# A change to a kernel

A Trainium2 kernel in raw Bass. Each change is traced through the code before it is run; then its result is given, and at the end why.

## The inputs

From the reference program:

~~~python
kernel_name = 'mk_audio_tower_d1_tok_audfeat512_r4_99af03'
~~~

The reference program's inputs, by name, type and shape:

~~~text
x: float32 [8, 256, 128]
L0_tok_Wf: float32 [128, 128]
L0_tok_bf: float32 [128]
L0_tok_Wi: float32 [128, 128]
L0_tok_bi: float32 [128]
L0_tok_Wh: float32 [128, 128]
L0_tok_bh: float32 [128]
L0_attn_q_w: float32 [128, 128]
L0_attn_kv_w: float32 [256, 128]
L0_ffn_gate_w: float32 [128, 16]
L0_ffn_gate_b: float32 [16]
L0_ffn_shared_w1: float32 [128, 192]
L0_ffn_shared_b1: float32 [192]
L0_ffn_shared_w2: float32 [96, 128]
L0_ffn_shared_b2: float32 [128]
L0_ffn_shared_act: float32 [5]
L0_ffn_expert_w1: float32 [16, 128, 192]
L0_ffn_expert_b1: float32 [16, 192]
L0_ffn_expert_w2: float32 [16, 96, 128]
L0_ffn_expert_b2: float32 [16, 128]
L0_ffn_expert_act: float32 [16, 5]
~~~

## The kernel

This version passes the check below. Parts that the changes do not touch are left out, as marked.

~~~python
from contextlib import ExitStack
import numpy as np
import concourse.bass as bass
from concourse import mybir
F32 = mybir.dt.float32
F32R = mybir.dt.float32r
ALU = mybir.AluOpType
ACT = mybir.ActivationFunctionType
AX_X = mybir.AxisListType.X
P = 128
B, T, D = 8, 256, 128
N = T + 1
W = N + 1
UNITS = B // 2
H, DH = 8, 16
PAIRS = H // 2
E, I = 16, 96
NE = E + 1
NF = -(-NE * I // P)
CH = 5
SCORE_SCALE = float(D) ** -0.5
EPS = 1e-5
SET_EXP_LN = 6
SET_EXP_TANH = 0
STEP = 3
LAST = slice(2 * W - 2 - STEP * (P - 1), 2 * W - 1, STEP)
# ... lines 27 to 42 stand in the diff
    mx = lambda s: [("max", s, c, t) for c in range(2) for t in range(PAIRS)]
    mixed = [p for pair in zip(mx(1), st(0)) for p in pair]
    return (mx(0) + [("mlast", 0)] + mx(1)[:1] + [("plast", 0)] + mx(1)[1:2] + st(0)[:2] + mixed[4:] + [("mlast", 1)]
            + [("pv", 0), ("norm", 0), ("plast", 1)] + st(1) + [("pv", 1), ("norm", 1)])
def plan(f, a, t):
    LONG = 9
    attention = [("A", *p) for p in attention_pieces()] if a else []
    tokens = [("T", "token", k) for k in range(9)] if t else []
# ... lines 51 to 80 stand in the diff
        names = ("zf", "zi", "zh") if (piece, numbers) == ("token", [0]) else SLOTS_OF.get(piece, ())
        uses += [(n, *numbers) if piece != "token" else (n,) for n in names]
    return uses
STEPS = {-2: (0, 0, 1), -1: (0, 1, 1), 0: (1, 1, 1), 2: (1, 1, 0), 3: (1, 0, 0)}
LOOPED = UNITS - 2
PLANS = {i: plan(*stages) for i, stages in STEPS.items()}
USES = {i: {name: n for n, name in enumerate(slot_uses(p))} for i, p in PLANS.items()}
assert len(USES[0]) % NSLOT == 0
# ... lines 89 to 93 left out
class Step:
    def __init__(self, kind, i):
        self.kind, self.i = kind, i
        self.plan = PLANS[kind]
    def unit(self, stage):
        return self.i + {"F": 0, "A": 1, "T": 2}[stage]
    def use(self, name):
        n = BASE[self.kind] + USES[self.kind][name]
        before = n // NSLOT
        if self.kind == 0:
            before = self.i * (len(USES[0]) // NSLOT) + before
        return n % NSLOT, before
def build(nc, x_in, consts_in, sel_in, w1_in, w2_in, spill, out):
    ctx = ExitStack()
    with ctx:
        def sb(name, shape, dt=F32):
            return ctx.enter_context(nc.sbuf_tensor(name, shape, dt))
        def sem(name):
            return ctx.enter_context(nc.semaphore(name))
        cst = sb("cst", [P, NCONST])
        sel = sb("sel", [P, NF, P], F32R)
        w1h = sb("w1h", [P, 2, NF, P], F32R)
        w1l = sb("w1l", [P, 2, NF, P], F32R)
        w2 = sb("w2", [P, NF, P])
        fpar = sb("fpar", [P, 7, NF])
# ... lines 119 to 124 stand in the diff
        fexp = sb("fexp", [P, 2, T])
        zmin = sb("zmin", [P, 3, 2, T])
        zpos = sb("zpos", [P, 2, T])
        zabs = sb("zabs", [P, 2, 2, T])
# ... lines 129 to 132 left out
        rmax = sb("rmax", [P, 2, N])
        half = sb("half", [P, 2, T])
        gate = sb("gate", [P, 2, T])
# ... lines 136 to 140 left out
        qs = sb("qs", [KR + H, 2, PAIRS, W], F32R)
        ks = sb("ks", [KR + H, 2, PAIRS, 2, W], F32R)
        vpad = sb("vpad", [P, 2, 2, H, 32])
        vlast = sb("vlast", [P, 2, P])
        bq = sb("bq", [KR, 2, 4 * P + 8], F32R)
        bk = sb("bk", [KR + H, 2, 4 * P + 8], F32R)
        mx = sb("mx", [P, 2, 2, H])
        mxl = sb("mxl", [P, 2])
        pt = sb("pt", [P, 2, H, W])
        pl = sb("pl", [P, 2, W])
        rden = sb("rden", [P, W])
        h2n = sb("h2n", [P, 2, W])
        xn2 = sb("xn2", [P, 2, W])
        stat2 = sb("stat2", [P, 2, W])
        gl = sb("gl", [P, 4, CH, E])
        oh = sb("oh", [P, 2, CH, E])
        gm = sb("gm", [P, 8, CH])
        cw = sb("cw", [P, CH, NE])
        cw2 = sb("cw2", [P, CH, E])
        cwp = sb("cwp", [P, CH, P])
        xh = sb("xh", [P, 2, W], F32R)
        xl = sb("xl", [P, 2, W], F32R)
        cwt = sb("cwt", [P, 2, W], F32R)
        h2 = sb("h2", [P, 2, W])
        gbuf = sb("gbuf", [P, NB, 2, W])
        ubuf = sb("ubuf", [P, NB, 2, W])
        tbuf = sb("tbuf", [P, NB, 2, W])
        te = sb("te", [P, NTE, 2, W])
        yo = stat2
        osb = sb("osb", [P, CH, P])
# ... lines 171 to 177 stand in the diff
        ident = const("ident")
        par = const("par").rearrange("p (k c) -> p k c", c=NF)
        B1G, B1U, ALPHA, GSCALE, SHIFT, CLG, CLU = range(7)
# ... lines 181 to 189 stand in the diff
                 "h2n h2 xh xl cwl gtop gexp cwp cwt gclip uclip th gg te b2 ffn osb sum").split()
        S = {n: sem("r_" + n) for n in names}
        block = ctx.enter_context(nc.Block())
        def ge(eng, name, value):
            if not isinstance(value, int) or value > 0:
                eng.wait_ge(S[name] if isinstance(name, str) else name, value)
        def slot(st, name):
            return slot_mem[st.use(name)[0]]
        def take(eng, st, name):
            i, before = st.use(name)
            ge(eng, free[i], before)
        def filled(eng, st, name):
            i, before = st.use(name)
            eng.wait_ge(full[i], before + 1)
        def released(eng, st, name):
            i, before = st.use(name)
            eng.wait_ge(free[i], before + 1)
        def fill(instr, st, name):
            instr.then_inc(full[st.use(name)[0]], 1)
        def release(instr, st, name):
            instr.then_inc(free[st.use(name)[0]], 1)
        def run(eng, pieces, unrolled=False):
            def step(kind, i):
                st = Step(kind, i)
# ... lines 214 to 224 left out
            step(LOOPED, LOOPED)
            step(LOOPED + 1, LOOPED + 1)
        x_units = x_in.rearrange("p (u s t) -> u p s t", u=UNITS, s=2)
        out_units = out.rearrange("(s u) n c -> u s n c", s=2)
# ... lines 229 to 239 stand in the diff
            def token(st, u, k):
                if k == 1 and u + 1 < UNITS:
                    released(sp, st, ("zh",))
                    sp.dma_start(xt[:, :, :], x_units[u + 1]).then_inc(s_x, 16)
            def project(st, u):
                for k, name in enumerate(("q", "k")):
                    ge(sp, name + "h", u + 1)
# ... lines 247 to 252 stand in the diff
                    sp.dma_start(qs[32 * r:32 * r + 32, :, :, :].bitcast(F32),
                                 spill[u][src].rearrange("(t p) s n -> p s t n", p=32)).then_inc(S["stack"], 16)
                for r, src in enumerate((2, 2, 3)):
                    by_head = spill[u][src].rearrange("(t i p) s n -> i p s t n", i=2, p=16)
                    for i in range(2):
                        sp.dma_start(ks[32 * r + 16 * i:32 * r + 16 * i + 16, :, :, i, :].bitcast(F32), by_head[i])\
                          .then_inc(S["stack"], 16)
            def store(st, u):
                released(sp, st, ("out",))
                for s in range(2):
                    dst = out_units[u]
                    sp.dma_start(dst[s, 0:256, :].rearrange("(c p) n -> p c n", p=P), osb[:, 2 * s:2 * s + 2, :])\
                      .then_inc(s_out, 16)
                    sp.dma_start(dst[s, 256:257, :], osb[ROWS[s]:ROWS[s] + 1, 4, :]).then_inc(s_out, 16)
            run(sp, {"token": token, "project": project, "out": store}, unrolled=True)
            sp.wait_ge(s_out, 64 * UNITS + 1)
        @block.gpsimd
        def _(pool):
            pool.memset(one[:, :], 1.0).then_inc(s_init, 1)
# ... lines 272 to 286 stand in the diff
                    ge(pool, "zmin", u + 1)
                    g.tensor_tensor(dlog, zmin[:, 1, :, :], zmin[:, 0, :, :], ALU.subtract).then_inc(S["dlog"], 1)
                    ge(pool, "ef", u + 1)
                    ge(pool, "dlog", u + 1)
                    g.tensor_tensor(wlog, dlog, zmin[:, 2, :, :], ALU.add).then_inc(S["wlog"], 1)
                    g.tensor_scalar(half[:, :, :], zabs[:, 0, :, :], 1.0, 0.5, ALU.add, ALU.mult).then_inc(S["half"], 1)
                elif k == 4:
                    ge(pool, "rmax", 2 * u + 2)
                    ge(pool, "es", u)
                    g.tensor_tensor(earg[:, 0, :, :], rmax[:, :, 0:T], rmax[:, :, 1:N], ALU.subtract).then_inc(S["dec"], 1)
                    g.tensor_tensor(earg[:, 1, :, :], wlog, rmax[:, :, 1:N], ALU.subtract).then_inc(S["trm"], 1)
                    ge(pool, "drel", u + 1)
                    g.tensor_tensor(earg[:, 2, :, :], dlog, drel[:, :, :], ALU.subtract).then_inc(S["rar"], 1)
                    g.tensor_tensor(fexp[:, :, :], rmax[:, :, 1:N], drel[:, :, :], ALU.subtract).then_inc(S["fin"], 1)
                elif k == 6:
                    ge(pool, "rfac", u + 1)
                    ge(pool, "gfac", u + 1)
                    g.tensor_tensor(gate[:, :, :], gate[:, :, :], half[:, :, :], ALU.mult).then_inc(S["rg"], 1)
                    ge(pool, "er", u + 1)
                    g.tensor_tensor(earg[:, 2, :, :], earg[:, 2, :, :], half[:, :, :], ALU.mult).then_inc(S["rr"], 1)
                    ge(pool, "rr", u + 1)
                    ge(pool, "eq", u + 1)
                    g.tensor_tensor(earg[:, 2, :, :], earg[:, 2, :, :], drel[:, :, :], ALU.add).then_inc(S["den"], 1)
# ... lines 310 to 323 stand in the diff
            a = nc.scalar.activation
            def tables(number):
                nc.scalar.add_instruction(mybir.InstLoadActFuncSet(
                    name=nc.get_next_instruction_name(), act_func_set_id=number, ins=[], outs=[]))
            def token(st, u, k):
                flat = lambda ap: ap.rearrange("p s t -> p (s t)")
                btok = const("btok")
                if k == 0:
                    ge(act, "h1", u)
                    for j, name in enumerate(("zf", "zi", "zh")):
                        filled(act, st, (name,))
                        release(a(flat(zs[:, j, :, :]), slot(st, (name,))[:, 0, :], ACT.Identity, bias=btok[:, j:j + 1]),
                                st, (name,))
                elif k == 1:
                    released(act, st, ("zi",))
                    a(zabs[:, :, :, :], zs[:, 0:2, :, :], ACT.Abs).then_inc(S["zabs"], 1)
                elif k == 2:
                    ge(act, "zabs", u + 1)
                    a(zabs[:, 0, :, :], zabs[:, 0, :, :], ACT.Exp, scale=-1.0).then_inc(S["ef"], 1)
                    a(zabs[:, 1, :, :], zabs[:, 1, :, :], ACT.Tanh, scale=0.5).then_inc(S["ti"], 1)
                    ge(act, "zmin", u + 1)
                    a(gate[:, :, :], zmin[:, 2, :, :], ACT.Tanh, scale=0.5).then_inc(S["tm"], 1)
# ... lines 346 to 348 left out
                elif k == 5:
                    ge(act, "dec", u + 1)
                    ge(act, "trm", u + 1)
                    a(earg[:, 0:2, :, :], earg[:, 0:2, :, :], ACT.Exp).then_inc(S["ed"], 1)
                    ge(act, "rar", u + 1)
                    a(earg[:, 2, :, :], earg[:, 2, :, :], ACT.Exp).then_inc(S["er"], 1)
                    ge(act, "fin", u + 1)
                    a(drel[:, :, :], drel[:, :, :], ACT.Exp, scale=-1.0).then_inc(S["eq"], 1)
                    a(fexp[:, :, :], fexp[:, :, :], ACT.Exp).then_inc(S["efin"], 1)
            def center(st, u, which):
                stat = (stat1, stat2)[which - 1]
                filled(act, st, ("cent", which))
                release(a(stat[:, :, :], slot(st, ("cent", which))[:, :, 0:W], ACT.Square), st, ("cent", which))
            def variance(st, u, which):
                stat = (stat1, stat2)[which - 1]
                if which == 2 or st.kind == -2:
                    tables(SET_EXP_LN)
                filled(act, st, ("var", which))
# ... lines 367 to 372 stand in the diff
                filled(act, st, ("q",))
# ... lines 374 to 379 stand in the diff
                    filled(act, st, (f"v{s}",))
                    src = slot(st, (f"v{s}",))[:, 0, 0:256].rearrange("p (cj i x) -> p cj i x", i=2, x=DH)
                    for i in range(2):
                        a(dst[:, :, 48 * i:48 * i + DH], src[:, :, i, :], ACT.Copy).then_inc(S["vpad"], 1)
                if st.kind == -2:
                    act.wait_ge(s_w1, 16)
                    a(w1h[:, :, :, :].rearrange("p k c n -> p (k c n)"), w1_stage, ACT.Copy).then_inc(s_seta, 1)
                    act.wait_ge(s_sel, 16)
                    a(sel[:, :, :].rearrange("p c n -> p (c n)"), sel_stage, ACT.Copy).then_inc(s_seta, 1)
            def mlast(st, u, s):
                name = ("mlast", s)
                filled(act, st, name)
                a(qs[KR:KR + H, s, :, 0:256], slot(st, name)[KR:KR + H, 1:2, 0:256].to_broadcast([H, PAIRS, 256]),
                  ACT.Copy, scale=-1.0).then_inc(S["nm"], 1)
            def plast(st, u, s):
                name = ("plast", s)
                filled(act, st, name)
                release(a(pl[:, s, :], slot(st, name)[:, 0, 0:W], ACT.Exp, scale=SCORE_SCALE), st, name)
            def st_(st, u, s, c, t):
                name = ("st", s, c, t)
                if (c, t) == (0, 0):
                    if s:
                        filled(act, st, ("pv", 0))
                    elif st.kind == -1:
                        act.wait_ge(s_setd, SETUP)
                    else:
                        ge(act, "h2n", 2 * u)
                filled(act, st, name)
                release(a(pt[:, c, 2 * t:2 * t + 2, :], slot(st, name)[:, :, 0:W], ACT.Exp, scale=SCORE_SCALE), st, name)
            def split(st, u):
                released(act, st, ("xc", 2))
                if st.kind != -1:
                    filled(act, st, ("u", NF - 1))
                a(xh[:, :, :], xn2[:, :, :], ACT.Copy).then_inc(S["xh"], 1)
            def route(st, u, k):
                if k == ROUTE - 2:
                    ge(act, "gtop", u + 1)
                    a(gm[:, 5, :], gm[:, 4, :], ACT.Exp).then_inc(S["gexp"], 1)
            def cwt_(st, u):
                filled(act, st, ("cwt",))
                a(cwt[:, :, 0:256], slot(st, ("cwt",))[:, 0, :].rearrange("p (s t) -> p s t", s=2), ACT.Copy)
# ... lines 421 to 427 stand in the diff
                if c >= NB:
                    ge(act, "gg", NF * u + c + 1 - NB)
                release(a(gbuf[:, c % NB, :, :], slot(st, ("g", c))[:, :, 0:W], ACT.Identity, bias=par[:, B1G, c:c + 1]),
# ... lines 431 to 433 left out
            def up_half(st, u, c):
                filled(act, st, ("u", c))
                if c >= NB:
                    ge(act, "te", NF * u + c + 1 - NB)
                release(a(ubuf[:, c % NB, :, :], slot(st, ("u", c))[:, :, 0:W], ACT.Identity, bias=fpar[:, UB, c:c + 1]),
                        st, ("u", c))
                if c == NF - 1:
                    tanh(u, c)
            def tanh(u, c):
                ge(act, "gclip", NF * u + c + 1)
                if c >= NB:
                    ge(act, "te", NF * u + c + 1 - NB)
                a(tbuf[:, c % NB, :, :], gbuf[:, c % NB, :, :], ACT.Tanh, scale=fpar[:, HA, c:c + 1])\
                    .then_inc(S["th"], 1)
            def out_(st, u):
                filled(act, st, ("out",))
                ge(act, s_out, 64 * u + 1)
                for k in range(CH):
                    last = a(osb[:, k, :].rearrange("p (d h) -> p h d", h=H),
# ... lines 453 to 468 stand in the diff
        @block.vector
        def _(dve):
            v = nc.vector
            def token(st, u, k):
                if k == 1:
                    released(dve, st, ("zh",))
                    ge(dve, "wlog", u)
                    v.tensor_scalar(zmin[:, :, :, :], zs[:, :, :, :], 0.0, None, ALU.min).then_inc(S["zmin"], 1)
                    v.tensor_scalar(zpos[:, :, :], zs[:, 2, :, :], 0.0, 0.5, ALU.max, ALU.add).then_inc(S["zpos"], 1)
                elif k == 3:
                    ge(dve, "wlog", u + 1)
                    for s in range(2):
                        v.tensor_tensor_scan(rmax[:, s, 1:N], wlog[:, s, :], wlog[:, s, :], 0.0, ALU.max, ALU.max)\
                            .then_inc(S["rmax"], 1)
                elif k == 4:
                    ge(dve, "tm", u + 1)
                    ge(dve, "zpos", u + 1)
                    v.scalar_tensor_tensor(gate[:, :, :], gate[:, :, :], -0.5, zpos[:, :, :], ALU.mult, ALU.add)\
# ... lines 487 to 489 left out
                    v.scalar_tensor_tensor(half[:, :, :], zabs[:, 1, :, :], 1.0, half[:, :, :], ALU.add, ALU.mult)\
                        .then_inc(S["rfac"], 1)
                elif k == 7:
                    ge(dve, "rg", u + 1)
                    ge(dve, "ed", u + 1)
                    v.tensor_tensor(gate[:, :, :], gate[:, :, :], earg[:, 1, :, :], ALU.mult).then_inc(S["term"], 1)
# ... lines 496 to 498 left out
                    for s in range(2):
                        v.tensor_tensor_scan(state[:, s, :], earg[:, 0, s, :], gate[:, s, :], 0.5, ALU.mult, ALU.add)\
# ... lines 501 to 506 left out
                elif k == 9:
                    ge(dve, "es", u + 1)
                    ge(dve, "rec", 2 * u + 2)
                    ge(dve, "h2n", 2 * u)
                    v.tensor_tensor(h1[:, :, 1:N], earg[:, 2, :, :], state[:, :, :], ALU.mult).then_inc(S["h1"], 1)
            def scale(st, u, which):
                name = ("xc", which)
                ge(dve, f"rs{which}", u + 1)
                filled(dve, st, name)
# ... lines 516 to 521 stand in the diff
                    release(v.tensor_tensor(lo[:, :, :], slot(st, (name,))[:, :, 0:W], hi[:, :, :].bitcast(F32),
                                            ALU.subtract), st, (name,))
                for s in range(2):
                    name = (f"v{s}",)
                    filled(dve, st, name)
                    ge(dve, "vpad", 4 * u + 2 * s + 2)
                    release(v.tensor_tensor(vlast[:, s, :], slot(st, name)[:, 0, 256:384], const("mask8"), ALU.mult),
                            st, name)
                if st.kind == -2:
                    parameters()
            def last_position(u):
                ge(dve, "stack", 16 * NSTACK * (u + 1))
                for s in range(2):
                    dq = bq[:, s, :].rearrange("p (t x) -> p t x", x=130)[:, :, KR:KR + 2]
                    v.tensor_tensor(dq, qs[0:KR, s, :, 256:257].bitcast(F32).to_broadcast([KR, PAIRS, 2]),
                                    const("maskp")[0:KR, :].unsqueeze(1).to_broadcast([KR, PAIRS, 2]), ALU.mult)\
                        .then_inc(S["bq"], 1)
                    dk = bk[:, s, :].rearrange("p (t x) -> p t x", x=130)[:, :, 0:2]
                    v.tensor_copy(dk, ks[:, s, :, :, 256].bitcast(F32)).then_inc(S["bk"], 1)
            def max_(st, u, s, c, t):
# ... lines 542 to 544 left out
                filled(dve, st, name)
                release(v.tensor_reduce(mx[:, s, c, 2 * t:2 * t + 2], slot(st, name)[:, :, 0:N], AX_X, ALU.max), st, name)
            def mlast(st, u, s):
                name = ("mlast", s)
                filled(dve, st, name)
                ge(dve, "nm", 2 * u + s + 1)
                release(v.tensor_reduce(mxl[KR:KR + H, s:s + 1], slot(st, name)[KR:KR + H, 0, 0:N], AX_X, ALU.max), st, name)
                released(dve, st, name)
                v.tensor_scalar(qs[KR:KR + H, s, :, 256], mxl[KR:KR + H, s:s + 1].to_broadcast([H, PAIRS]), -1.0, None,
                                ALU.mult).then_inc(S["nml"], 1)
            def norm(st, u, s):
                name = ("pv", s)
                filled(dve, st, name)
                v.reciprocal(rden[:, :], slot(st, name)[:, 1, 0:W]).then_inc(S["rden"], 1)
                ge(dve, "rden", 2 * u + s + 1)
                release(v.tensor_tensor(rden[:, :], slot(st, name)[:, 0, 0:W], rden[:, :], ALU.mult), st, name)
                released(dve, st, name)
                v.tensor_tensor(h2n[:, s, 0:N], rden[:, 0:N], h1[:, s, 0:N], ALU.add).then_inc(S["h2n"], 1)
            def wide(ap):
                return ap.unsqueeze(2).to_broadcast([P, CH, E])
            def gate_(st, u):
                filled(dve, st, ("gate",))
                release(v.tensor_tensor(gl[:, 0, :, :],
                                        slot(st, ("gate",))[:, 0, 0:CH * E].rearrange("p (k e) -> p k e", e=E),
                                        const("gate_b").unsqueeze(1).to_broadcast([P, CH, E]), ALU.add), st, ("gate",))
            def route(st, u, k):
                after = lambda n: ge(dve, "cwl", u * SMALL + n)
                done = lambda ins: ins.then_inc(S["cwl"], 1)
                rank = const("rank").unsqueeze(1).to_broadcast([P, CH, E])
                if k in (0, 1, 2):
                    r, n = ((0, 0), (0, 3), (1, 6))[k]
                    if k == 0:
                        released(dve, st, ("gate",))
# ... lines 578 to 597 left out
                elif k == 4:
                    ge(dve, "gexp", u + 1)
                    done(v.tensor_scalar(gm[:, 6, :], gm[:, 5, :], 1.0, None, ALU.add))
# ... lines 601 to 604 left out
                    done(v.tensor_tensor(cw[:, :, 0:E], oh[:, 0, :, :], wide(gm[:, 7, :]), ALU.mult))
# ... lines 606 to 608 left out
                    done(v.tensor_tensor(cw[:, :, 0:E], cw[:, :, 0:E], cw2[:, :, :], ALU.add))
                    after(17)
                    done(v.tensor_copy(cwp[:, :, 0:NE].bitcast(F32R), cw[:, :, :]))
                    after(18)
                    done(v.tensor_tensor(cwp[:, :, 32:32 + NE], cw[:, :, :], cwp[:, :, 0:NE], ALU.subtract))
# ... lines 614 to 640 stand in the diff
                ins.then_inc(s_setd, 1)
                dve.wait_ge(s_setd, steps[0])
            def parameters():
                raw = par[:, CLG:CLU + 1, :].rearrange("p k c -> p (k c)")
                dve.wait_ge(s_seta, 3)
                then(v.scalar_tensor_tensor(clt[:, 0, :], raw, 0.0, clt[:, 2, :], ALU.max, ALU.add))
                cg, cu = clt[:, 0, 0:NF], clt[:, 0, NF:2 * NF]
                then(v.tensor_copy(fpar[:, GHI, :], cg))
                then(v.tensor_scalar(fpar[:, GLO, :], cg, -1.0, None, ALU.mult))
                then(v.tensor_tensor(fpar[:, UHI, :], par[:, SHIFT, :], cu, ALU.add))
                then(v.tensor_tensor(fpar[:, ULO, :], par[:, SHIFT, :], cu, ALU.subtract))
                then(v.tensor_tensor(fpar[:, UB, :], par[:, B1U, :], par[:, SHIFT, :], ALU.add))
                then(v.tensor_scalar(fpar[:, HA, :], par[:, ALPHA, :], 0.5, None, ALU.mult))
                then(v.tensor_scalar(fpar[:, WSC, :], par[:, GSCALE, :], 0.5, None, ALU.mult))
                dve.wait_ge(s_w2, 16)
                then(v.tensor_tensor(w2[:, :, :], w2[:, :, :], fpar[:, WSC, :].unsqueeze(2).to_broadcast([P, NF, P]),
                                     ALU.mult))
# ... lines 658 to 667 stand in the diff
                return nc.tensor.matmul(out_, lhsT, rhs, start=start, stop=stop, **k)
            def token(st, u, k):
                if k:
                    return
                pe.wait_ge(s_x, 16 * (u + 1))
                wtok = const("wtok").rearrange("p (k n) -> p k n", n=P)
                xall = xt[:, :, :].rearrange("p s t -> p (s t)")
                for j, name in enumerate(("zf", "zi", "zh")):
                    take(pe, st, (name,))
                    fill(mm(slot(st, (name,))[:, 0, :], wtok[:, j, :], xall), st, (name,))
            def centered(st, u, name, which):
                take(pe, st, name)
                ge(pe, ("h1", "h2n")[which - 1], (u + 1, 2 * u + 2)[which - 1])
                for s in range(2):
                    last = mm(slot(st, name)[:, s, 0:W], const("cmat"), (h1, h2n)[which - 1][:, s, :])
                fill(last, st, name)
            def center(st, u, which):
                centered(st, u, ("cent", which), which)
            def scale(st, u, which):
                centered(st, u, ("xc", which), which)
            def variance(st, u, which):
                name = ("var", which)
                take(pe, st, name)
                released(pe, st, ("cent", which))
                for s in range(2):
# ... lines 693 to 698 stand in the diff
                    for s in range(2):
                        last = mm(slot(st, (name,))[:, s, 0:W], const("w" + name), xn1[:, s, :])
                    fill(last, st, (name,))
                for s in range(2):
                    name = (f"v{s}",)
                    take(pe, st, name)
                    for c in range(2):
                        mm(slot(st, name)[:, 0, c * P:(c + 1) * P], xn1[:, s, c * P:(c + 1) * P], const("wv"))
                    fill(mm(slot(st, name)[:, 0, 256:384], xn1[:, s, 256:257].to_broadcast([P, P]), const("wv")), st, name)
            def max_(st, u, s, c, t):
# ... lines 709 to 714 stand in the diff
                fill(last, st, name)
            def mlast(st, u, s):
                name = ("mlast", s)
                take(pe, st, name)
                ge(pe, "bq", 2 * u + 2)
                for k in range(H):
                    t, i = divmod(k, 2)
                    mm(slot(st, name)[:, 0, 0:W], bq[:, s, t * P:(t + 1) * P], ks[0:KR, 1 - s, t, i, :],
                       start=(k == 0), stop=(k == H - 1))
                released(pe, st, ("max", s, 1, PAIRS - 1))
                for c in range(2):
                    last = mm(slot(st, name)[KR:KR + H, 1, c * P:(c + 1) * P], mx[:, s, c, :], ident)
                fill(last, st, name)
            def plast(st, u, s):
                name = ("plast", s)
                take(pe, st, name)
                ge(pe, "nm", 2 * u + s + 1)
                ge(pe, "nml", 2 * u + s + 1)
                ge(pe, "bk", 2 * u + 2)
                for t in range(PAIRS):
                    last = mm(slot(st, name)[:, 0, 0:W], bk[:, 1 - s, t * P:(t + 1) * P], qs[:, s, t, :],
                              start=(t == 0), stop=(t == PAIRS - 1))
                fill(last, st, name)
            def st_(st, u, s, c, t):
                name = ("st", s, c, t)
                take(pe, st, name)
                for i in range(2):
                    last = mm(slot(st, name)[:, i, 0:W], ks[:, 1 - s, t, i, c * P:(c + 1) * P], qs[:, s, t, :])
                fill(last, st, name)
            def pv(st, u, s):
# ... lines 745 to 751 left out
                ones32 = const("ones32")
                for c in range(2):
                    released(pe, st, ("st", s, c, PAIRS - 1))
                    for i in range(2):
                        for bank in range(2):
                            for t in range(PAIRS):
                                lhsT = ones32[:, 32 * i:32 * i + 32] if bank else vpad[:, 1 - s, c, 2 * t + i, :]
                                last = mm(o[32 * t:32 * t + 32, bank, 0:W], lhsT, pt[:, c, 2 * t + i, :],
                                          start=False, stop=(c == 1 and i == 1))
                fill(last, st, name)
            def gate_(st, u):
# ... lines 763 to 765 left out
                for k in range(CH):
# ... lines 767 to 769 left out
                    last = mm(slot(st, name)[:, 0, k * E:(k + 1) * E], lhsT, const("gate_w"))
                fill(last, st, name)
            def cwt_(st, u):
# ... lines 773 to 775 left out
                for k in range(CH):
                    last = nc.tensor.transpose(slot(st, name)[:, k // 4, (k % 4) * P:(k % 4 + 1) * P], cwp[:, k, :], ident)
                fill(last, st, name)
            def half_(st, u, c, k):
                name = ("gu"[k], c)
                if (c, k) == (0, 0):
                    ge(pe, "xl", u + 1)
                    if st.kind == 0:
                        pe.wait_ge(s_setd, SETUP)
                take(pe, st, name)
                for s in range(2):
                    o = slot(st, name)[:, s, 0:W]
                    mm(o, w1h[:, k, c, :], xh[:, s, :], stop=False)
                    mm(o, w1h[:, k, c, :], xl[:, s, :], start=False, stop=False)
                    last = mm(o, w1l[:, k, c, :], xh[:, s, :], start=False)
                fill(last, st, name)
            def gate_half(st, u, c):
                half_(st, u, c, 0)
            def up_half(st, u, c):
                half_(st, u, c, 1)
            def cw_(st, u, c):
                name = ("cw", c)
                take(pe, st, name)
                if c == 0:
                    pe.wait_ge(s_seta, 5)
                    ge(pe, "h2", u + 1)
# ... lines 802 to 826 stand in the diff
                     "u": up_half, "cw": cw_, "down": down, "out": out_})
def layout(inputs):
    f = lambda n: np.asarray(inputs[n])
    j = np.arange(P)
    perm = (j % DH) * H + j // DH
    x = f("x")[[0, 4, 1, 5, 2, 6, 3, 7]].transpose(2, 0, 1).reshape(P, B * T)
    feats = NF * P
    expert_of = np.minimum(np.arange(feats) // I, NE)
    def per_feature(shared, expert):
        v = np.concatenate([np.asarray(expert).reshape(E), np.asarray(shared).reshape(1), np.zeros(1, np.float32)])
        return v[expert_of].reshape(NF, P).T
    def features(a):
        v = np.concatenate([a.reshape(-1), np.zeros(feats - NE * I, np.float32)])
        return v.reshape(NF, P).T
# ... lines 841 to 845 left out
    pad = np.zeros((P, feats - NE * I), np.float32)
    w1 = np.concatenate([w1[:, :, 0::2].reshape(P, -1), pad, w1[:, :, 1::2].reshape(P, -1), pad], axis=1)
    w2 = np.concatenate([f("L0_ffn_expert_w2"), f("L0_ffn_shared_w2")[None]])[:, :, perm].reshape(NE * I, D)
    w2 = np.concatenate([w2, pad.T]).reshape(NF, P, D).transpose(1, 0, 2).reshape(P, NF * D)
    b2 = np.concatenate([f("L0_ffn_expert_b2"), f("L0_ffn_shared_b2")[None]])[:, perm]
# ... lines 851 to 856 left out
    mask8 = np.zeros((P, P), np.float32)
    mask8[j // DH, j] = 1.0
    maskp = np.stack([(j // DH) % 2 == 0, (j // DH) % 2 == 1], axis=1).astype(np.float32)
    hot = np.zeros((P, H), np.float32)
    hot[KR + np.arange(H), np.arange(H)] = 1.0
    parts = {
# ... lines 863 to 889 left out
~~~

## The check

Each version is built for the chip and then run in the instruction-level simulator with its race detector on. The run must end, and the outputs must be finite and agree with the reference within bounds. A version can fail by a data race, a semaphore race, a deadlock, NaN or inf, wrong values, a read of memory that it has not written, or a refusal by the build. The simulator fills memory that was never written with NaN and refuses most reads of bytes that still belong to an earlier tile. The race detector takes semaphore waits and drains, with what follows from them, as order. Queue order serves between TensorE's matmuls and transposes, except in the row-tile case below; on another engine it does not order a compute instruction's write after an earlier compute instruction's read, whatever the distance. It also counts as data races, when nothing orders them, two engines on one PSUM bank and 32-partition quadrant, reads included; two matmuls from different row tiles of one tiling mode into one bank and quadrant; and two Pool instructions in which different Q7 cores both read or both write the same 16 partitions, the cores being counted from each operand's start partition. A wait on an engine's compute instruction covers its earlier compute instructions. Most reads of SBUF or PSUM bytes last written under another tensor's name are refused, padding included.

## Change 1, to the kernel above

~~~diff
--- before.py
+++ after.py
@@ -27,16 +27,19 @@
 ROWS = ((N - 1 - LAST.start) // STEP, P - 1)
 CONSTS = {}
 _at = 0
-for _name, _n in (("wtok", 3 * P), ("btok", 3), ("cmat", P), ("omat", P), ("wq", P), ("wk", P), ("wv", P),
-                  ("ident", P), ("ones32", 64), ("mask8", P), ("maskp", 2), ("hot", H), ("gate_w", E),
+for _name, _n in (("wtok", 3 * P), ("btok", 3), ("cmat", P), ("omat", P), ("hot", H), ("wq", P), ("wk", P), ("wv", P),
+                  ("ident", P), ("ones32", 64), ("mask8", P), ("maskp", 2), ("gate_w", E),
                   ("gate_b", E), ("rank", E), ("b2", P), ("par", 7 * NF)):
     CONSTS[_name] = (_at, _at + _n)
     _at += _n
 NCONST = _at
+NFIRST = CONSTS["wq"][0]
 KR = 96
-NSLOT = 3
+NSLOT = 4
 NB = 3
-NTE = 4
+NTE = 8
+BURSTS = ((0, 4), (4, 8), (8, NF))
+BURST_AT = {5: 0, 9: 1}
 ROUTE = 5
 def attention_pieces():
     st = lambda s: [("st", s, c, t) for c in range(2) for t in range(PAIRS)]
@@ -51,30 +54,36 @@
     both = lambda which: [x for x in (("A", which, 2), ("T", which, 1)) if (a if x[0] == "A" else t)]
     rest = {0: both("center"), 1: both("variance"), 2: both("scale") + [("T", "project")] * t + [("A", "gate")] * a}
     out = []
+    if t and not f:
+        out += tokens
+        tokens = []
     for beat in range(NF):
         if beat < LONG:
             here = attention[len(attention) * beat // LONG:len(attention) * (beat + 1) // LONG]
         else:
             here = rest.get(beat - LONG, [("A", "route", beat - LONG - 3)] * (a and beat - LONG >= 3))
-        third = -(-len(here) // 3) if beat < LONG else len(here)
-        out += [("F", "g", beat)] * f + here[:third] + [("F", "u", beat)] * f + here[third:2 * third]
-        if f and beat >= 1:
-            out.append(("F", "cw", beat - 1))
-        out += here[2 * third:]
+        parts = 4 if beat < LONG else 1
+        cut = [len(here) * n // parts for n in range(parts)] + [len(here)] * (5 - parts)
+        quarter = [here[x:y] for x, y in zip(cut, cut[1:])]
+        out += [("F", "g", beat)] * f + quarter[0]
+        out += [("F", "clip_up", beat - 1)] * (f and beat > 0) + quarter[1] + [("F", "u", beat)] * f
+        out += [("F", "gated", beat - 1)] * (f and beat > 0) + quarter[2]
+        out += [("F", "cw", beat - 1)] * (f and beat > 0) + quarter[3] + [("F", "clip_gate", beat)] * f
         if beat < LONG:
             out += tokens[beat:beat + 1]
         if t and beat == LONG - 1:
             out.append(("T", "token", 9))
-        if f and beat >= 3:
-            out.append(("F", "down", beat - 3))
+        if f and beat in BURST_AT:
+            out.append(("F", "down", BURST_AT[beat]))
     route = [("A", "route", k) for k in range(NF - LONG - 3, ROUTE)] if a else []
-    out += route[:1] + [("F", "cw", NF - 1)] * f + [("A", "split")] * a + route[1:2]
-    out += [("F", "down", c) for c in range(NF - 3, NF)] * f + route[2:] + [("F", "sum")] * f
+    out += [("F", "clip_up", NF - 1), ("F", "gated", NF - 1)] * f + route[:1] + [("F", "cw", NF - 1)] * f
+    out += [("A", "split")] * a + route[1:] + [("F", "down", len(BURSTS) - 1)] * f
     out += [("A", "cwt"), ("A", "keep")] * a + [("F", "out")] * f
     return out
 SLOTS_OF = {"g": ("g",), "u": ("u",), "cw": ("cw",), "max": ("max",), "mlast": ("mlast",), "plast": ("plast",),
             "st": ("st",), "pv": ("pv",), "center": ("cent",), "variance": ("var",), "scale": ("xc",), "project": ("q", "k", "v0", "v1"),
-            "gate": ("gate",), "cwt": ("cwt",), "out": ("out",)}
+            "gate": ("gate",), "cwt": ("cwt",), "down": ("down",),
+            "out": ("out",)}
 def slot_uses(pieces):
     uses = []
     for _, piece, *numbers in pieces:
@@ -119,6 +128,7 @@
         clt = sb("clt", [P, 3, 2 * NF])
         one = sb("one", [P, 1])
         eps = sb("eps", [P, 1])
+        credit = sb("credit", [P, 1])
         xt = sb("xt", [P, 2, T])
         zs = sb("zs", [P, 3, 2, T])
         earg = zs
@@ -171,7 +181,6 @@
         sel_stage = te[:, :, :, :].rearrange("p c s n -> p (c s n)")[:, 0:NF * P]
         w1_stage = pt[:, :, :, :].rearrange("p c h n -> p (c h n)")[:, 0:2 * NF * P]
         slot_mem = [ctx.enter_context(nc.psum_tensor(f"slot{i}", [P, 2, 512], F32)) for i in range(NSLOT)]
-        acc = ctx.enter_context(nc.psum_tensor("acc", [P, 2, 512], F32))
         def const(name):
             a, b = CONSTS[name]
             return cst[:, a:b]
@@ -181,9 +190,10 @@
         UB, HA, GHI, GLO, UHI, ULO, WSC = range(7)
         full = [sem(f"psum_full{i}") for i in range(NSLOT)]
         free = [sem(f"psum_free{i}") for i in range(NSLOT)]
-        s_const, s_sel, s_w1, s_w2 = sem("const_loaded"), sem("sel_loaded"), sem("w1_loaded"), sem("w2_loaded")
+        s_first, s_const, s_sel, s_w1, s_w2 = sem("first_loaded"), sem("const_loaded"), sem("sel_loaded"), sem("w1_loaded"), sem("w2_loaded")
         s_x, s_out = sem("x_loaded"), sem("out_stored")
-        s_init = sem("tiles_cleared")
+        s_init, s_clear, s_hot = sem("constants_set"), sem("tiles_cleared"), sem("hot_rows_written")
+        s_zero = sem("tiles_zeroed")
         s_seta, s_setd = sem("act_setup"), sem("dve_setup")
         names = ("zs zmin zpos zabs ef ti tm dlog wlog rmax half drel rfac gfac dec trm rar fin ed eq er efin rg rr den "
                  "term state rec es h1 rs1 rs2 qh kh vpad spill stack bq bk nm nml rden "
@@ -229,11 +239,13 @@
         NSTACK = 9
         SMALL = 19
         SETUP = 10
-        INIT = 14
+        INIT = 4
+        ZEROED = 7
         @block.sync
         def _(sp):
-            sp.dma_start(cst[:, :], consts_in).then_inc(s_const, 16)
             sp.dma_start(xt[:, :, :], x_units[0]).then_inc(s_x, 16)
+            sp.dma_start(cst[:, 0:NFIRST], consts_in[:, 0:NFIRST]).then_inc(s_first, 16)
+            sp.dma_start(cst[:, NFIRST:], consts_in[:, NFIRST:]).then_inc(s_const, 16)
             sp.dma_start(w1_stage, w1_in).then_inc(s_w1, 16)
             sp.dma_start(sel_stage, sel_in).then_inc(s_sel, 16)
             sp.dma_start(w2[:, :, :], w2_in.rearrange("p (c n) -> p c n", n=P)).then_inc(s_w2, 16)
@@ -247,6 +259,8 @@
                     released(sp, st, (name,))
                     sp.dma_start(spill[u][2 * k:2 * k + 2].rearrange("k p s n -> p k s n"),
                                  (qhl, khl)[k][:, :, :, :].bitcast(F32)).then_inc(S["spill"], 16)
+                if st.kind == -2:
+                    sp.wait_ge(s_zero, 1)
                 ge(sp, "h2n", 2 * u)
                 sp.wait_ge(S["spill"], 32 * (u + 1))
                 for r, src in enumerate((0, 1, 0)):
@@ -272,15 +286,10 @@
             pool.memset(eps[:, :], EPS).then_inc(s_init, 1)
             pool.memset(rmax[:, :, 0:1], 0.0).then_inc(s_init, 1)
             pool.memset(h1[:, :, :], 0.5).then_inc(s_init, 1)
-            pool.memset(h2n[:, :, N:W], 0.5).then_inc(s_init, 1)
-            tiles = (bq, bk, cwt[:, :, N:W], qs[KR:KR + H, :, :, N:W], ks[0:KR, :, :, :, :], vpad, cwp)
-            for n, tile in enumerate(tiles):
-                pool.wait_ge(s_init, 5 + n)
-                pool.memset(tile[tuple(slice(None) for _ in tile.shape)].bitcast(F32), 0.0).then_inc(s_init, 1)
-            pool.wait_ge(s_init, 5 + len(tiles))
-            pool.memset(cw[:, :, E:NE], 1.0).then_inc(s_init, 1)
-            pool.wait_ge(s_init, 1)
-            pool.memset(one[:, :], 1.0).then_inc(s_out, 1)
+            pool.wait_ge(s_init, 4)
+            pool.memset(credit[:, :], 1.0).then_inc(s_out, 1)
+            pool.wait_ge(s_out, 1)
+            pool.memset(vpad[:, :, :, :, :], 0.0).then_inc(s_clear, 1)
             g = nc.gpsimd
             def token(st, u, k):
                 if k == 2:
@@ -310,14 +319,15 @@
             def cw_(st, u, c):
                 ge(pool, "gg", NF * u + c + 1)
                 released(pool, st, ("cw", c))
-                ge(pool, "ffn", NF * u + max(c + 1 - NTE, 0))
+                if c >= NTE:
+                    burst = next(b for b, (_, end) in enumerate(BURSTS) if end > c - NTE)
+                    filled(pool, st, ("down", burst))
                 g.tensor_tensor(te[:, c % NTE, :, :], tbuf[:, c % NB, :, :], ubuf[:, c % NB, :, :], ALU.mult)\
                     .then_inc(S["te"], 1)
-            pool.wait_ge(s_init, 13)
-            pool.wait_ge(s_out, 1)
-            pool.wait_ge(s_const, 16)
+            pool.wait_ge(s_clear, 1)
+            pool.wait_ge(s_first, 16)
             g.tensor_copy(ks[KR:KR + H, :, :, :, :].rearrange("p s t i n -> p s (t i) n"),
-                          const("hot")[KR:KR + H, :].unsqueeze(1).unsqueeze(3).to_broadcast([H, 2, H, W])).then_inc(s_init, 1)
+                          const("hot")[KR:KR + H, :].unsqueeze(1).unsqueeze(3).to_broadcast([H, 2, H, W])).then_inc(s_hot, 1)
             run(pool, {"token": token, "cw": cw_})
         @block.scalar
         def _(act):
@@ -367,6 +377,8 @@
                 release(a(stat[:, :, :], slot(st, ("var", which))[:, :, 0:W], ACT.Ln, bias=eps[:, :]), st, ("var", which))
                 released(act, st, ("var", which))
                 a(stat[:, :, :], stat[:, :, :], ACT.Exp, scale=-0.5).then_inc(S[f"rs{which}"], 1)
+                if st.kind == -2:
+                    clamps()
                 if which == 1 or st.kind == LOOPED:
                     tables(SET_EXP_TANH)
             def project(st, u):
@@ -374,6 +386,8 @@
                 a(qh[:, :, :], slot(st, ("q",))[:, :, 0:W], ACT.Copy).then_inc(S["qh"], 1)
                 filled(act, st, ("k",))
                 a(kh[:, :, :], slot(st, ("k",))[:, :, 0:W], ACT.Copy).then_inc(S["kh"], 1)
+                if st.kind == -2:
+                    act.wait_ge(s_clear, 1)
                 ge(act, "h2n", 2 * u)
                 for s in range(2):
                     dst = vpad[:, s, :, :, :].rearrange("p c (j i) x -> p (c j) (i x)", i=2)
@@ -421,7 +435,8 @@
                 release(a(cwt[:, :, 256], slot(st, ("cwt",))[:, 1, ROWS[0]:ROWS[1] + 1:ROWS[1] - ROWS[0]], ACT.Copy),
                         st, ("cwt",))
             def keep(st, u):
-                ge(act, "sum", u)
+                if st.kind != -1:
+                    released(act, st, ("down", len(BURSTS) - 1))
                 a(h2[:, :, :], h2n[:, :, :], ACT.Copy).then_inc(S["h2"], 1)
             def gate_half(st, u, c):
                 filled(act, st, ("g", c))
@@ -453,16 +468,17 @@
                              slot(st, ("out",))[:, k // 4, (k % 4) * P:(k % 4 + 1) * P].rearrange("p (h d) -> p h d", h=H),
                              ACT.Copy)
                 release(last, st, ("out",))
-            tables(SET_EXP_LN)
+            def clamps():
+                raw = par[:, CLG:CLU + 1, :].rearrange("p k c -> p (k c)")
+                act.wait_ge(s_const, 16)
+                a(clt[:, 0, :], raw, ACT.Abs).then_inc(s_seta, 1)
+                act.wait_ge(s_seta, 1)
+                a(clt[:, 1, :], clt[:, 0, :], ACT.Exp, scale=-1.0).then_inc(s_seta, 1)
+                act.wait_ge(s_seta, 2)
+                a(clt[:, 2, :], clt[:, 1, :], ACT.Ln, bias=one[:, :]).then_inc(s_seta, 1)
+            tables(SET_EXP_TANH)
             act.wait_ge(s_init, INIT)
-            act.wait_ge(s_const, 16)
-            raw = par[:, CLG:CLU + 1, :].rearrange("p k c -> p (k c)")
-            a(clt[:, 0, :], raw, ACT.Abs).then_inc(s_seta, 1)
-            act.wait_ge(s_seta, 1)
-            a(clt[:, 1, :], clt[:, 0, :], ACT.Exp, scale=-1.0).then_inc(s_seta, 1)
-            act.wait_ge(s_seta, 2)
-            a(clt[:, 2, :], clt[:, 1, :], ACT.Ln, bias=one[:, :]).then_inc(s_seta, 1)
-            tables(SET_EXP_TANH)
+            act.wait_ge(s_first, 16)
             run(act, {"token": token, "center": center, "variance": variance, "project": project, "mlast": mlast,
                       "plast": plast, "st": st_, "split": split, "route": route, "cwt": cwt_, "keep": keep,
                       "g": gate_half, "u": up_half, "out": out_})
@@ -516,6 +532,8 @@
                 xn, stat = ((xn1, stat1), (xn2, stat2))[which - 1]
                 release(v.tensor_tensor(xn[:, :, :], slot(st, name)[:, :, 0:W], stat[:, :, :], ALU.mult), st, name)
             def project(st, u):
+                if st.kind == -2:
+                    dve.wait_ge(s_const, 16)
                 for name, hi, lo in (("q", qh, ql), ("k", kh, kl)):
                     filled(dve, st, (name,))
                     ge(dve, name + "h", u + 1)
@@ -614,27 +632,37 @@
             def split(st, u):
                 ge(dve, "xh", u + 1)
                 v.tensor_tensor(xl[:, :, :], xn2[:, :, :], xh[:, :, :].bitcast(F32), ALU.subtract).then_inc(S["xl"], 1)
-            def up_half(st, u, c):
+            def clip_gate(st, u, c):
                 released(dve, st, ("g", c))
                 p = c % NB
                 v.tensor_scalar(gbuf[:, p, :, :], gbuf[:, p, :, :], fpar[:, GHI, c:c + 1], fpar[:, GLO, c:c + 1],
                                 ALU.min, ALU.max).then_inc(S["gclip"], 1)
-            def cw_(st, u, c):
+            def clip_up(st, u, c):
+                released(dve, st, ("u", c))
                 p = c % NB
-                released(dve, st, ("u", c))
                 v.tensor_scalar(ubuf[:, p, :, :], ubuf[:, p, :, :], fpar[:, UHI, c:c + 1], fpar[:, ULO, c:c + 1],
                                 ALU.min, ALU.max).then_inc(S["uclip"], 1)
+            def gated(st, u, c):
+                p = c % NB
                 ge(dve, "th", NF * u + c + 1)
                 v.scalar_tensor_tensor(tbuf[:, p, :, :], tbuf[:, p, :, :], 1.0, gbuf[:, p, :, :], ALU.add, ALU.mult)\
                     .then_inc(S["gg"], 1)
+            def cw_(st, u, c):
+                p = c % NB
                 filled(dve, st, ("cw", c))
                 ge(dve, "uclip", NF * u + c + 1)
                 release(v.tensor_tensor(ubuf[:, p, :, :], slot(st, ("cw", c))[:, :, 0:W], ubuf[:, p, :, :], ALU.mult),
                         st, ("cw", c))
-            def sum_(st, u):
-                ge(dve, "ffn", NF * u + NF)
-                ge(dve, "h2", u + 1)
-                v.tensor_tensor(yo[:, :, :], acc[:, :, 0:W], h2[:, :, :], ALU.add).then_inc(S["sum"], 1)
+            def down(st, u, b):
+                name = ("down", b)
+                filled(dve, st, name)
+                if b == 0:
+                    ge(dve, "h2", u + 1)
+                else:
+                    released(dve, st, ("down", b - 1))
+                last = b == len(BURSTS) - 1
+                release(v.tensor_tensor((yo if last else h2)[:, :, :], slot(st, name)[:, :, 0:W], h2[:, :, :], ALU.add),
+                        st, name)
             steps = [0]
             def then(ins):
                 steps[0] += 1
@@ -658,10 +686,16 @@
                 dve.wait_ge(s_seta, 4)
                 then(v.tensor_tensor(w1l[:, :, :, :].rearrange("p k c n -> p (k c n)"), w1_stage,
                                      w1h[:, :, :, :].rearrange("p k c n -> p (k c n)").bitcast(F32), ALU.subtract))
-            dve.wait_ge(s_const, 16)
+            for tile in (ks[0:KR, :, :, :, :], qs[KR:KR + H, :, :, N:W], bq[:, :, :], bk[:, :, :], cwt[:, :, N:W]):
+                v.memset(tile.bitcast(F32), 0.0).then_inc(s_zero, 1)
+            v.memset(h2n[:, :, N:W], 0.5).then_inc(s_zero, 1)
+            v.memset(cwp[:, :, :], 0.0).then_inc(s_zero, 1)
+            v.memset(cw[:, :, E:NE], 1.0)
+            dve.wait_ge(s_first, 16)
             dve.wait_ge(s_init, INIT)
             run(dve, {"token": token, "scale": scale, "project": project, "max": max_, "mlast": mlast, "norm": norm,
-                      "gate": gate_, "route": route, "split": split, "u": up_half, "cw": cw_, "sum": sum_})
+                      "gate": gate_, "route": route, "split": split, "clip_gate": clip_gate, "clip_up": clip_up,
+                      "gated": gated, "cw": cw_, "down": down})
         @block.tensor
         def _(pe):
             def mm(out_, lhsT, rhs, start=True, stop=True, **k):
@@ -693,6 +727,8 @@
                     last = mm(slot(st, name)[:, s, 0:W], const("omat"), (stat1, stat2)[which - 1][:, s, :])
                 fill(last, st, name)
             def project(st, u):
+                if st.kind == -2:
+                    pe.wait_ge(s_const, 16)
                 released(pe, st, ("xc", 1))
                 for name in ("q", "k"):
                     take(pe, st, (name,))
@@ -709,6 +745,9 @@
                 name = ("max", s, c, t)
                 if (s, c, t) == (0, 0, 0):
                     ge(pe, "stack", 16 * NSTACK * (u + 1))
+                    if st.kind == -1:
+                        pe.wait_ge(s_zero, ZEROED)
+                        pe.wait_ge(s_hot, 1)
                 take(pe, st, name)
                 for i in range(2):
                     last = mm(slot(st, name)[:, i, 0:W], qs[0:KR, s, t, c * P:(c + 1) * P], ks[0:KR, 1 - s, t, i, :])
@@ -802,25 +841,29 @@
                 for s in range(2):
                     last = mm(slot(st, name)[:, s, 0:W], sel[:, c, :], cwt[:, s, :])
                 fill(last, st, name)
-            def down(st, u, c):
-                if c == 0:
-                    ge(pe, "sum", u)
+            def down(st, u, b):
+                name = ("down", b)
+                take(pe, st, name)
+                begin, end = BURSTS[b]
+                if b == 0:
                     for s in range(2):
-                        mm(acc[:, s, 0:W], const("b2"), cwt[:, s, :].bitcast(F32), stop=False)
-                ge(pe, "te", NF * u + c + 1)
-                for s in range(2):
-                    last = mm(acc[:, s, 0:W], w2[:, c, :], te[:, c % NTE, s, :], start=False, stop=(c == NF - 1))
-                last.then_inc(S["ffn"], 1)
+                        mm(slot(st, name)[:, s, 0:W], const("b2"), cwt[:, s, :].bitcast(F32), stop=False)
+                for c in range(begin, end):
+                    ge(pe, "te", NF * u + c + 1)
+                    for s in range(2):
+                        last = mm(slot(st, name)[:, s, 0:W], w2[:, c, :], te[:, c % NTE, s, :],
+                                  start=(c == begin and b > 0), stop=(c == end - 1))
+                fill(last, st, name)
             def out_(st, u):
                 name = ("out",)
                 take(pe, st, name)
-                ge(pe, "sum", u + 1)
+                released(pe, st, ("down", len(BURSTS) - 1))
                 for k in range(CH):
                     s, c = divmod(k, 2)
                     src = yo[:, s, c * P:(c + 1) * P] if k < 4 else yo[:, :, :].rearrange("p s t -> p (s t)")[:, LAST]
                     last = nc.tensor.transpose(slot(st, name)[:, k // 4, (k % 4) * P:(k % 4 + 1) * P], src, ident)
                 fill(last, st, name)
-            pe.wait_ge(s_const, 16)
+            pe.wait_ge(s_first, 16)
             pe.wait_ge(s_init, INIT)
             run(pe, {"token": token, "center": center, "variance": variance, "scale": scale, "project": project, "max": max_,
                      "mlast": mlast, "plast": plast, "st": st_, "pv": pv, "gate": gate_, "cwt": cwt_, "g": gate_half,
~~~

### Trace

1. Hunks in order.
- `CONSTS`: `hot` moves before `wq`; `NFIRST` = 384+3+128+128+8 = 651. `NSLOT` 4, `NTE` 8, `BURSTS` (0,4),(4,8),(8,13), with NF = ceil(17·96/128) = 13.
- `plan`: tokens 0 to 8 first when there is no F stage; new pieces `clip_up`, `gated`, `clip_gate`; `down` at beats 5, 9 and the end; `sum` goes.
- `SLOTS_OF` gains `down`; `credit` added; PSUM `acc` removed.
- New semaphores `s_first`, `s_clear`, `s_hot`, `s_zero`; `INIT` 4, `ZEROED` 7.
- SP: `cst` loaded in two DMAs; `sp.wait_ge(s_zero, 1)`.
- Pool: most memsets leave; `cw_` waits on `down` slots; `hot` copy signals `s_hot`.
- ACT: `clamps()` moved into `variance`; `s_clear` wait; `keep` wait changed.
- DVE: takes over the memsets; `down` adds into `h2`/`yo`.
- PE: `down` per burst into a slot; waits on `s_const`, `s_zero`, `s_hot`.

2. Slot count. Does `assert len(USES[0]) % NSLOT == 0` hold? F: g, u, cw 13 each, `out` 1 = 40, plus 3 `down` = 43. A: max 16, st 16, mlast, plast, pv 2 each = 38; cent, var, xc, gate, cwt = 5; total 43. T: zf, zi, zh 3; cent, var, xc 3; project 4 = 10. Sum 96, divisible by 4. The old sum 93 is divisible by 3, matching the passing code. PSUM: 4 slots × 2 banks = 8 banks, as before.

3. SBUF. `te` grows by 4·2·258·4 = 8256 B per partition, `credit` by 4 B. Printed tiles: `cst` 1714·4 = 6856, `sel` 6656, `w1h`/`w1l` 26624, `w2` 6656, `qs` 8256, `ks` 16512, `pt` 16512, `gbuf`/`ubuf`/`tbuf` 18576, `te` 16512, token tiles about 29000, eight [P,2,W] tiles 16512, the rest about 17000: near 186 KB. Lines 129 to 140 hold further tiles (`h1`, `xn1`, `stat1`, `qhl`, `khl`, `drel`, `state`), so the total cannot be formed. It may come near 208 KiB; no verdict rests on it.

4. Split constants. Step -2 reads `wtok`, `btok`, `cmat`, `omat`, `hot`, all below 651, behind `s_first`. `wq` is read in PE `project` after `pe.wait_ge(s_const, 16)`; `mask8` in DVE `project` after `dve.wait_ge(s_const, 16)`; `par` in `clamps` after `act.wait_ge(s_const, 16)`. `s_seta` order on ACT: clamps give 1 to 3 in `variance`, then `w1h` 4 and `sel` 5 in `project`, the old numbering. `SET_EXP_LN` is loaded in step -2's `variance` before the Ln.

5. Pool memsets. `credit` follows `pool.wait_ge(s_init, 4)`, `vpad` follows `pool.wait_ge(s_out, 1)`, the `hot` copy follows `pool.wait_ge(s_clear, 1)`. The first four memsets stand unchanged. ACT writes `vpad` after `act.wait_ge(s_clear, 1)`.

6. DVE memsets against other writers. The memset of `ks[0:KR]` is the first `s_zero` increment; SP's stack DMAs into `ks` follow `sp.wait_ge(s_zero, 1)`. Pool writes `ks[96:104]`, disjoint partitions. PE reads `ks`, `bq` after `s_zero` ≥ 7 and `s_hot`. Could `s_zero` ≥ 1 be met by another increment? All seven come from one DVE queue, which the Trainium skill's page "PSUM — Partial Sum Buffer" calls strict FIFO; the count is fixed.

7. The unsignalled `v.memset(cw[:, :, E:NE], 1.0)`. `bq`/`bk` writes in `last_position` follow DVE self-waits such as `dve.wait_ge(s_setd, steps[0])` in `parameters`. `cwt[:, :, N:W]` and `h2n[:, :, N:W]` are read by PE after the `s_zero` wait. ACT `keep` reads `h2n` after `filled(("cwt",))`, a PE instruction later than that wait.

8. `te` ring, 8 deep. Is `te[c % 8]` overwritten while a burst reads it? c=8..11 overwrite indices 0..3, c-8 ≤ 3, burst 0: `filled(pool, ("down", 0))`. c=12 overwrites index 4, end 8 > 4, burst 1. For c<8 the wait on `ffn` is gone. Previous readers: burst 2 of unit u-1 reads indices 0..4, burst 1 indices 4..7. Pool's `released(pool, ("cw", c))` follows DVE's `filled(("cw", c))`, a PE matmul of unit u, later than those bursts. `sel_stage` aliases `te`; PE `cw_` waits `s_seta` ≥ 5 first.

9. Deadlock around bursts. Down 0 at the end of beat 5 needs `te` 0..3, from `cw` 3 in beat 4. Down 1 at beat 9 needs `te` 7, from `cw` 7 in beat 8. Pool c=8 (beat 9) needs down 0; c=12 needs down 1; down 2 needs `te` 12 after `cw` 12. All point backwards. ACT g(c) needs `gg` of c-3, made in beat c-2; ACT u(c) needs `te` of c-3, made in beat c-2. `gated` c-1 in beat c needs `th` c-1; the tanh call for middle chunks sits in lines 431 to 433, left out. Its `gclip` c-1 now comes at the end of beat c-1. For c=12 `up_half` calls tanh on ACT, waiting for `clip_gate` 12, which needs only the release of g 12. DVE pieces before `clip_gate` 12 (route 0, clip_up 11, gated 11, cw 11) need nothing after ACT's u 12.

10. Ring reuse across units, c<3. ACT g(0) writes `gbuf[0]`, last read by `gated` 12. PE g(0) waits `xl`, written by DVE `split`, placed after `gated` 12. `ubuf[0]`, `tbuf[0]` were read by Pool `te` 12; PE down 2 waited for it before u(0) and g(0) were filled. Both close.

11. `h2` accumulation. Down 0: `ge(dve, "h2", u + 1)`; down b>0: `released(("down", b-1))` orders the same-engine read after write. `keep` overwrites `h2` after `released(act, ("down", 2))`; in step -1 nothing has read it. Step 3 has no `keep`.

12. `yo = stat2`. DVE down 2 writes it; among the last readers are DVE `scale` 2 and PE `variance` 2. `filled(("down", 2))` covers PE. For the DVE read: `scale` is followed by DVE waits on later DVE instructions (`after(n)` in `route`). Step 3 inherits those of step 2. PE `out_` reads after `released(pe, ("down", 2))`. Waiting on `free` stays exact, since the next user of that slot lies later on PE.

13. Slot waits overtaken? Pool's `filled(("down", 0))` at c=8 comes long after the slot is reused; `full` only grows, and the wait still implies the first fill. All `full` increments come from PE, whose matmuls complete in program order.

14. PSUM flags. Burst 0: `b2` matmuls start each bank, the rest accumulate. Bursts 1, 2: `start=True` at `c == begin` for each s, one bank per s. `cwt` is overwritten by ACT `cwt_` after `filled(("cwt",))`, later on PE than `cw` 12 and down 0. Sum: h2 + three partials + bias, same as before.

15. Token order in steps -2, -1. Tokens 0..8 run first, token 9 at beat 8. In step -1 token 9 waits `h2n` ≥ 2, after `norm` 1 in plan order. ACT token 0 waits `h1` ≥ 1 from step -2. Tables: step -1 tokens run under `SET_EXP_TANH`, loaded at the end of step -2's `variance`.

16. Weighing. No printed line leaves an access unordered or a wait unmet. The riskiest new access is Pool's write to `te[c % NTE]` for c<8 without the `ffn` wait, closed by `released(pool, st, ("cw", c))`. The open risk is SBUF space, which cannot be summed. The forecast is a pass.

Verdict before the run: it passes the check (chance of passing: 66 in 100).

### Result

The version failed with a data race.

~~~text
RaceCondition: Serialization hazard (Pool instruction with Q7 core 0 reading SBUF partitions 96-111 then Pool instruction with Q7 core 6 reading SBUF partitions 96-111): the earlier instruction is Pool instruction #11 and engine Pool is only synchronized with Pool instructions through #10 when the current instruction issues; two Q7 cores both reading, or both writing, the same 16 SBUF partitions at the same time can corrupt data and hang the Pool engine (seen on trn2 hardware). Make the Pool engine wait for the earlier instruction's completion before it issues the current one.
Earlier instruction:
I-165 :  PL TensorCopy wait:S[first_loaded]>=16 out=[dt.float32r@ks_set+396288:[[4128, 8], [1, 4128]]] in=[dt.float32@cst_set+156547:[[1624, 8], [0, 2], [1, 8], [0, 258]]]  update:S[hot_rows_written]++1
Current instruction:
I-167 :  PL TensorTensor wait:S[r_zmin]>=1 out=[dt.float32@xn1_set:[[516, 128], [258, 2], [1, 256]]] in=[dt.float32@zmin_set+512:[[1536, 128], [1, 512]], dt.float32@zmin_set:[[1536, 128], [1, 512]]] op=AluOpType.subtract  update:S[r_dlog]++1
~~~

## Trying a fix

The race is between two Pool instructions. I-165, #11, copies `hot` into `ks[KR:KR + H]`: its operand starts at partition 96, so Q7 core 0 reads partitions 96-111's group. I-167, token 2's `dlog` subtraction, spans 128 partitions, so core 6 reads that group. Pool is synchronized only through #10, the `vpad` memset behind `pool.wait_ge(s_clear, 1)`. I-167 waits for `zmin`, but that chain starts from DVE's `INIT`. Before the change the copy raised `s_init` and `INIT` was 14, counting it; now it raises `s_hot`, `INIT` is 4, and only PE waits for `s_hot`, in step -1. A Pool wait for `s_hot` before `run` is needed. There it also puts the copy before `wlog`, hence before DVE's read of `ks` in `last_position`. The earlier Pool memsets all span 128 partitions.

~~~diff
--- before.py
+++ after.py
@@ -329,4 +329,5 @@
             g.tensor_copy(ks[KR:KR + H, :, :, :, :].rearrange("p s t i n -> p s (t i) n"),
                           const("hot")[KR:KR + H, :].unsqueeze(1).unsqueeze(3).to_broadcast([H, 2, H, W])).then_inc(s_hot, 1)
+            pool.wait_ge(s_hot, 1)
             run(pool, {"token": token, "cw": cw_})
         @block.scalar
~~~

The new wait puts the completion of I-165 before every later Pool instruction, all of whose printed operands start at partition 0. It cannot deadlock: the copy needs only `s_clear` and the first constant DMA, and its one increment makes `s_hot` 1. No memory is added. The remaining risk is a second fault hidden until now in the reordered bursts, or in aliases that the left-out lines hold; the printed waits around `te`, `h2` and `stat2` close. Chance of passing: 82 in 100.

The patched version failed with a data race.

~~~text
RaceCondition: Single-core race (core 0)
WRITE(rden) without proper synchronization with prior op READ(rden) which is DVE instruction #75, but this WRITE is only synchronized with DVE instructions through #74.
Prior Instruction I-1352 : DVE TensorTensor wait:S[psum_free0]>=11 out=[dt.float32@h2n_set:[[516, 128], [1, 257]]] in=[dt.float32@rden_set:[[258, 128], [1, 257]], dt.float32@h1_set:[[516, 128], [1, 257]]] op=AluOpType.add  update:S[r_h2n]++1
Current Instruction I-1354 : DVE Reciprocal wait:S[psum_full2]>=13 out=[dt.float32@rden_set:[[258, 128], [1, 258]]] in=[dt.float32@slot2_set+512:[[1024, 128], [1, 258]]]  update:S[r_rden]++1
~~~

### A second try, on top of the first

The first fault is gone: the Pool race no longer shows, and another one it hid does. I-1352, DVE #75, is the `h2n` addition of one `norm` and reads `rden`; I-1354 is the next `norm`'s reciprocal and overwrites it. DVE is synchronized only through #74, since `released` covers the multiplication before the addition, not the addition. The early counts 11 and 13 point to step -1. There `if t and not f: out += tokens` moves tokens 0 to 8 ahead of all attention, so no DVE piece stands between `norm` 0 (attention index 28, beat 6) and `norm` 1 (39, beat 8); token 7 stood there before and likely supplied a later self-wait. In the loop `cw_` supplies it through `uclip`. A wait at the reciprocal itself for every earlier `h2n` addition holds whatever the plan puts between.

~~~diff
--- before.py
+++ after.py
@@ -575,4 +575,5 @@
                 name = ("pv", s)
                 filled(dve, st, name)
+                ge(dve, "h2n", 2 * u + s)
                 v.reciprocal(rden[:, :], slot(st, name)[:, 1, 0:W]).then_inc(S["rden"], 1)
                 ge(dve, "rden", 2 * u + s + 1)
~~~

Each `norm` raises `h2n` once, so 2u+s is exactly the count of additions before this reciprocal; the wait covers the read in I-1352 and cannot deadlock, as those additions are earlier on DVE. Later increments come after the wait. The other printed DVE writes after reads keep their own waits or distinct columns. What remains is that steps 0 to 3, with the burst order, may not yet have been reached, and left-out lines may hold a similar reliance. Chance of passing: 77 in 100.

The patched version passed the check.

The pass confirms both waits together; the Pool wait alone had already ended the first race. The patched version was not run on a chip. It cures both faults and gives up only the overlap of the `hot` copy with later Pool work. That token 7 supplied the earlier self-wait was a guess at left-out lines.

## Why change 1 failed

Rule of the first fault, from the check and the message: cores are counted from each operand's start partition, and two cores may not read the same 16 partitions unordered. Until the change, DVE's wait for all 14 `s_init` increments protected the pair: `zmin` could not be raised before the copy had finished.

Rule of the second fault, from the check: outside TensorE, queue order does not order a compute instruction's write after an earlier compute instruction's read. The reciprocal of the second `norm` needs a wait that covers the preceding `h2n` addition. In step -1 the interleaved tokens had stood between the two before the change.

For the first pair the message reports corruption and hangs on trn2. The Trainium skill's page "GPSIMD Engine Reference" agrees that consecutive Pool instructions are no barrier.

The trace in hindsight. Step 5 stopped short. Its "the `hot` copy follows `pool.wait_ge(s_clear, 1)`" is true, but it checked each Pool set-up instruction against the one before it and never the copy against the one after it. Step 1 recorded both "`INIT` 4" and "`hot` copy signals `s_hot`" but did not ask what the old `s_init` count had ordered. Step 6 followed `s_hot` only to TensorE's read of `ks`.

The old count could be formed from the diff: 5 + 7 + 1 + 1 = 14, the copy's increment being the last.

Step 16's "No printed line leaves an access unordered" is therefore false. Step 3's `cst` width of 1714 is also wrong: the sum is 1624, or 6496 B. So is its "the rest about 17000": those tiles come to about 23000 B, and the printed tiles to near 191 KB.

Step 15 missed the second fault, which the first try's run brought out. It saw that tokens 0 to 8 now run first in step -1, but not that this leaves the two `norm` pieces with no DVE piece between them. The message's counts fit that step: `pv` 0 is slot use 40, so slot 0 and count 11, and `pv` 1 is use 50, so slot 2 and count 13.

To carry over. When the operands of two Pool instructions start at different partitions, so that different Q7 cores both read or both write the same 16 partitions, and the earlier one gets a new semaphore or a start-up count such as `INIT` shrinks, check that the later one still waits for it, directly or through another engine's wait. This holds even when both instructions only read, and read different tensors. When a change moves pieces away from between two others on one engine, check whether a buffer they reuse, such as `rden`, had its order from the moved pieces.
